# A change to a kernel

A Trainium2 kernel in Tile for eight cores. Each change is traced through the code before it is run; then its result is given, and at the end why.

## The inputs

From the reference program:

~~~python
kernel_name = 'mk_xattn_ffn_d1_seqx_r4_258176'
~~~

The reference program's inputs, by name, type and shape, before any split over the cores:

~~~text
x: bfloat16 [32, 100, 256]
ctx_1024: bfloat16 [32, 361, 256]
L0_xattn_Wq: bfloat16 [256, 256]
L0_xattn_bq: bfloat16 [256]
L0_xattn_Wk: bfloat16 [256, 256]
L0_xattn_bk: bfloat16 [256]
L0_xattn_Wv: bfloat16 [256, 256]
L0_xattn_bv: bfloat16 [256]
L0_xattn_gamma: bfloat16 [256]
L0_xattn_beta: bfloat16 [256]
L0_ffn_ln_g: bfloat16 [256]
L0_ffn_ln_b: bfloat16 [256]
L0_ffn_rW: bfloat16 [256, 8]
L0_ffn_rb: bfloat16 [8]
L0_ffn_W1: bfloat16 [8, 256, 512]
L0_ffn_b1: bfloat16 [8, 512]
L0_ffn_W2: bfloat16 [8, 512, 256]
L0_ffn_b2: bfloat16 [8, 256]
~~~

## The kernel

This version passes the check below.

~~~python
import itertools
from concourse import mybir
import concourse.bass as bass
from concourse.libnrt import (
    PhysicalAddress,
    get_dma_mask_from_physical,
    logical_to_physical_core_id,
)
F = mybir.ActivationFunctionType
A = mybir.AluOpType
X = mybir.AxisListType.X
BF = mybir.dt.bfloat16
F32 = mybir.dt.float32
I32 = mybir.dt.int32
EPS = 1e-5
NB, SQ, SK, D, H, DH, E, HF = 4, 100, 361, 256, 16, 16, 8, 512
T = NB * SQ
KW = 368
CORES = ("core_a", "core_b", "hbm")
def input_shard_spec():
    return {"x": (CORES, None, None), "ctx_1024": (CORES, None, None)}
def rows(t):
    return t[:].flatten_outer_dims()
def to_rank0(arm):
    rank = arm.logical % 8
    dst = logical_to_physical_core_id(arm.logical - rank, arm.node_id_4 & 1, trn_type="TRN2")
    pa = PhysicalAddress.from_phys(dst)
    assert pa.rid == arm.pa.rid
    masks = []
    for r in range(1, 8):
        src = logical_to_physical_core_id(arm.logical - rank + r, arm.node_id_4 & 1, trn_type="TRN2")
        masks.append(get_dma_mask_from_physical(src, dst))
    incs = sum(bin(m).count("1") for m in masks)
    return rank, pa, masks[rank - 1] if rank else 0, incs
def kernel(tc, ins, outs):
    nc = tc.nc
    with (
        tc.sbuf_pool(name="const", bufs=1) as cp,
        tc.sbuf_pool(name="work", bufs=2) as wk,
        tc.psum_pool(name="ps_st", bufs=2) as ps_st,
        tc.psum_pool(name="ps_mm", bufs=3) as ps_mm,
        tc.psum_pool(name="ps_av", bufs=1) as ps_av,
        tc.manual_schedule(engines={mybir.EngineType.Pool}),
    ):
        fast_path(tc, nc, ins, outs, cp, wk, ps_st, ps_mm, ps_av)
def fast_path(tc, nc, ins, outs, cp, wk, ps_st, ps_mm, ps_av):
    x = cp.tile([128, NB, D], BF, name="x")
    xin = rows(ins["x"])
    cT = [cp.tile([128, 2, KW], BF, name=f"cT{b}") for b in range(NB)]
    starts = [0, SK, 2 * SK, NB * SK - KW]
    ctx = rows(ins["ctx_1024"])
    wn = {n: cp.tile([128, 2, D], BF, name="wn" + n) for n in "qkv"}
    def load_x(b):
        n = 4 if b < NB - 1 else 3
        nc.sync.dma_start(out=x[0:32 * n, b, :], in_=bass.AP(tensor=xin.tensor, offset=b * SQ * D, ap=[[25 * D, n], [D, 32], [1, D]]))
        if n == 3:
            nc.sync.dma_start(out=x[96:121, b, :], in_=xin[NB * SQ - 25:NB * SQ, :])
            nc.sync.dma_start(out=x[121:128, b, :], in_=xin[0:7, :])
    def load_c(b):
        nc.sync.dma_start_transpose(out=cT[b][:], in_=ctx[starts[b]:starts[b] + KW, :])
    def load_w(n, eng):
        eng.dma_start(out=wn[n][:], in_=ins["L0_xattn_W" + n][:].rearrange("(c p) i -> p c i", p=128))
    vq = cp.tile([2, 128], BF, name="vq")
    load_x(0)
    load_w("q", nc.scalar)
    load_w("k", nc.scalar)
    load_c(0)
    dum = cp.tile([1, 2], F32, name="dum")
    ones = cp.tile([128, 128], BF, name="ones")
    nc.gpsimd.memset(ones[:], 1.0)
    ident = cp.tile([128, 128], BF, name="ident")
    nc.gpsimd.affine_select(out=ident[:], in_=ones[:], pattern=[[-1, 128]], compare_op=A.is_equal, fill=0.0, base=0, channel_multiplier=1)
    sel = cp.tile([128, 4, 25], BF, name="sel")
    nc.gpsimd.tensor_copy(sel[:], ident[:].rearrange("p (g r) -> p g r", r=32)[:, :, 0:25])
    mh = cp.tile([128, 2 * NB], F32, name="mh")
    nc.gpsimd.memset(mh[:], -0.5)
    mi = cp.tile([128, 4], I32, name="mi")
    nc.gpsimd.iota(mi[:], pattern=[[-16, 4]], base=64, channel_multiplier=1)
    nc.gpsimd.dma_start(out=vq[:], in_=ins["L0_xattn_bq"][:].rearrange("(c p) -> c p", p=128))
    nc.scalar.activation(dum[:], mh[0:1, 0:2], F.Exp)
    mv1 = cp.tile([128, NB, 2], F32, name="mv1")
    rs1 = cp.tile([128, NB], F32, name="rs1")
    dec = cp.tile([128, NB, D], BF, name="dec")
    def ln1(b):
        st = wk.tile([128, 6], F32, name="bst")
        nc.vector.bn_stats(st[:], x[:, b, :])
        nc.vector.bn_aggr(mv1[:, b, :], st[:])
        ve1 = wk.tile([128, 1], F32, name="ve1")
        nc.vector.tensor_scalar(ve1[:], mv1[:, b, 1:2], EPS, None, A.add)
        nc.gpsimd.tensor_tensor(rs1[:, b:b + 1], ve1[:], mh[:, 0:1], A.pow)
        nc.vector.tensor_scalar(dec[:, b, :], x[:, b, :], mv1[:, b, 0:1], rs1[:, b:b + 1], A.subtract, A.mult)
    mand = tc.manual_schedule(engines={mybir.EngineType.DVE})
    mand.__enter__()
    man = tc.manual_schedule(engines={mybir.EngineType.PE, mybir.EngineType.Activation})
    man.__enter__()
    mi2 = cp.tile([128, 4], I32, name="mi2")
    nc.vector.tensor_scalar(mi2[:], mi[:], 63, None, A.bitwise_and)
    mask4 = cp.tile([128, 4], F32, name="mask4")
    nc.vector.tensor_scalar(mask4[:], mi2[:], 16.0, None, A.is_lt)
    mask = cp.tile([128, 4, SQ], BF, name="mask")
    for m in range(4):
        nc.vector.tensor_scalar(mask[:, m, :], ones[:, 0:SQ], mask4[:, m:m + 1], None, A.mult)
    ln1(0)
    load_w("v", nc.sync)
    for b in range(1, NB):
        load_x(b)
        load_c(b)
    bv = cp.tile([128, D], BF, name="bv")
    gam = cp.tile([128, D], BF, name="gam")
    bet = cp.tile([128, D], BF, name="bet")
    rb = cp.tile([SQ, E], BF, name="rb")
    for t, n in ((bv, "L0_xattn_bv"), (bet, "L0_xattn_beta"), (gam, "L0_xattn_gamma"), (rb, "L0_ffn_rb")):
        nc.sync.dma_start(out=t[:], in_=ins[n][:].partition_broadcast(t.shape[0]))
    vr = cp.tile([36, 128], BF, name="vr")
    nc.sync.dma_start(out=vr[32:34, :], in_=ins["L0_ffn_ln_g"][:].rearrange("(c p) -> c p", p=128))
    nc.sync.dma_start(out=vr[34:36, :], in_=ins["L0_ffn_ln_b"][:].rearrange("(c p) -> c p", p=128))
    nc.sync.dma_start(out=vr[0:32, :], in_=ins["L0_ffn_b1"][:].rearrange("e (c p) -> (e c) p", p=128))
    rW = cp.tile([128, 2, E], BF, name="rW")
    nc.sync.dma_start(out=rW[:], in_=ins["L0_ffn_rW"][:].rearrange("(c p) e -> p c e", p=128))
    b2 = cp.tile([E, D], BF, name="b2")
    nc.sync.dma_start(out=b2[:], in_=ins["L0_ffn_b2"][:, :])
    w1 = [cp.tile([128, 4, 2, HF], BF, name=f"w1{h}") for h in range(2)]
    w2 = [cp.tile([128, 4, 4, D], BF, name=f"w2{h}") for h in range(2)]
    for h in range(2):
        es = slice(4 * h, 4 * h + 4)
        nc.sync.dma_start(out=w1[h][:], in_=ins["L0_ffn_W1"][es].rearrange("e (c p) f -> p e c f", p=128))
        nc.sync.dma_start(out=w2[h][:], in_=ins["L0_ffn_W2"][es].rearrange("e (c p) f -> p e c f", p=128))
    wT = {}
    def wtrans(n, eng):
        wT[n] = cp.tile([128, 2, D], BF, name="wT" + n)
        p = ps_mm.tile([128, 2, D], BF, name="mm")
        for i in range(2):
            for o in range(2):
                nc.tensor.transpose(p[:, i, 128 * o:128 * o + 128], wn[n][:, o, 128 * i:128 * i + 128], ident[:])
        eng(wT[n][:], p[:])
    wtrans("q", nc.vector.tensor_copy)
    qv = ps_mm.tile([128, 2], BF, name="mm")
    nc.tensor.transpose(qv[:], vq[:], ident[0:2, 0:2])
    bqT = cp.tile([128, 2], F32, name="bqT")
    nc.scalar.copy(bqT[:], qv[:])
    wtrans("k", nc.scalar.copy)
    vT = cp.tile([128, 36], F32, name="vT")
    b1c = lambda e, c: vT[:, 4 * e + c:4 * e + c + 1]
    bqc = lambda c: bqT[:, c:c + 1]
    lgc = lambda c: vT[:, 32 + c:33 + c]
    lbc = lambda c: vT[:, 34 + c:35 + c]
    def vecs():
        vps = ps_mm.tile([128, 36], BF, name="mm")
        nc.tensor.transpose(vps[:], vr[:], ident[0:36, 0:36])
        nc.vector.tensor_copy(vT[:], vps[:])
    kT = [cp.tile([128, 2, KW], BF, name=f"kT{b}") for b in range(NB)]
    unit = cp.tile([1, 4, 32], BF, name="unit")
    nc.gpsimd.memset(unit[:], 0.0)
    nc.gpsimd.memset(unit[:, :, DH:DH + 1], 1.0)
    va = [cp.tile([128, 3, H, 32], BF, name=f"va{b}") for b in range(NB)]
    for b in range(NB):
        nc.gpsimd.memset(va[b][:, :, :, DH:32], 0.0)
        nc.gpsimd.memset(va[b][:, :, :, DH:DH + 1], 1.0)
    NP = 8
    pts = [cp.tile([128, 3 * 800], BF, name=f"pt{i}") for i in range(NP)]
    io8 = cp.tile([SQ, E], F32, name="io8")
    io8i = cp.tile([SQ, E], I32, name="io8i")
    nc.gpsimd.iota(io8i[:], pattern=[[1, E]], base=0, channel_multiplier=0)
    nc.gpsimd.tensor_copy(io8[:], io8i[:])
    ee = cp.tile([SQ, NB], F32, name="ee")
    nc.gpsimd.memset(ee[:], 2.718281828459045)
    zz = cp.tile([E, 400], BF, name="zz")
    nc.gpsimd.memset(zz[:], 0.0)
    qm = [cp.tile([128, 2, 4, SQ], BF, name=f"qm{b}") for b in range(NB)]
    def qproj(b):
        dps = ps_mm.tile([128, 2, 128], BF, name="mm")
        for c in range(2):
            nc.tensor.transpose(dps[:, c, :], dec[:, b, 128 * c:128 * c + 128], ident[:])
        dT = wk.tile([128, 2, SQ], BF, name="dT")
        nc.vector.tensor_copy(dT[:].rearrange("p c (g r) -> p c g r", r=25), dps[:].rearrange("p c (g r) -> p c g r", r=32)[:, :, :, 0:25])
        yield
        qps = ps_mm.tile([128, 2, SQ], F32, name="mm")
        for o in range(2):
            for c in range(2):
                nc.tensor.matmul(qps[:, o, :], wT["q"][:, c, 128 * o:128 * o + 128], dT[:, c, :], start=c == 0, stop=c == 1)
        qs = wk.tile([128, 2, SQ], BF, name="qs")
        nc.vector.tensor_tensor(qs[:], qps[:], bqT[:].unsqueeze(2).to_broadcast([128, 2, SQ]), A.add)
        nc.vector.tensor_tensor(qm[b][:], qs[:].unsqueeze(2).to_broadcast([128, 2, 4, SQ]), mask[:].unsqueeze(1).to_broadcast([128, 2, 4, SQ]), A.mult)
        yield
    def qmask(b, r, o):
        return qm[b][r, o, :, :]
    rs3s = [cp.tile([128, 2], F32, name=f"rs3{b}") for b in range(NB)]
    def base(b):
        sc = wk.tile([128, 2], F32, name="sc")
        nc.gpsimd.tensor_scalar(sc[:, 0:1], rs3s[b][:, 0:1], 1.0, None, A.add)
        nc.gpsimd.tensor_tensor(sc[:, 1:2], rs3s[b][:, 0:1], mv3[:, b, 0:1], A.mult)
        nc.gpsimd.tensor_scalar(s0[:, b, :], x1[:, b, :], sc[:, 0:1], sc[:, 1:2], A.mult, A.subtract)
    xb = cp.tile([128, NB, D], F32, name="xb")
    x1 = cp.tile([128, NB, D], F32, name="x1")
    mv2 = cp.tile([128, NB, 2], F32, name="mv2")
    mv3 = cp.tile([128, NB, 2], F32, name="mv3")
    rcd = cp.tile([128, NB, H], F32, name="rcd")
    s0 = cp.tile([128, NB, D], BF, name="s0")
    lg = cp.tile([SQ, NB, E], F32, name="lg")
    zT = [cp.tile([128, 2, 2 * SQ], BF, name=f"zT{g}") for g in range(2)]
    def kproj(b):
        for o in range(2):
            kps = ps_mm.tile([128, KW], F32, name="mm")
            for c in range(2):
                nc.tensor.matmul(kps[:], wT["k"][:, c, 128 * o:128 * o + 128], cT[b][:, c, :], start=c == 0, stop=c == 1)
            nc.scalar.copy(kT[b][:, o, :], kps[:])
            yield
    def vproj(b):
        for c3 in range(3):
            vps = ps_mm.tile([128, D], F32, name="mm")
            for c in range(2):
                nc.tensor.matmul(vps[:], cT[b][:, c, 120 * c3:120 * c3 + 128], wT["v"][:, c, :], start=c == 0, stop=c == 1)
            nc.vector.tensor_tensor(va[b][:, c3, :, 0:DH], vps[:].rearrange("p (h d) -> p h d", h=H), bv[:].rearrange("p (h d) -> p h d", h=H), A.add)
            if c3 == 0 and b == NB - 1:
                nc.gpsimd.memset(va[b][0:KW - SK, 0, :, :], 0.0)
            yield
    def krows(b, c3):
        return 120 if c3 < 2 else (121 if b < NB - 1 else 128)
    def score(i):
        b, o, c3 = i // 6, i // 3 % 2, i % 3
        pt = pts[2 * b + o]
        st = ps_st.tile([128, 2, 512], F32, name="st")
        for j in range(2):
            r = slice(64 * j, 64 * j + 64)
            nc.tensor.matmul(st[:, j, 0:400], kT[b][r, o, 120 * c3:120 * c3 + 128], qmask(b, r, o), start=True, stop=True)
        nc.scalar.activation(pt[:, 800 * c3:800 * c3 + 800].rearrange("p (j n) -> p j n", j=2), st[:, :, 0:400], F.Exp)
    avs, tps = {}, {}
    def values(b, o):
        if o == 0:
            avs[b] = ps_av.tile([128, 512], F32, name="av")
            nc.tensor.matmul(avs[b][:, 4 * SQ:512], unit[:].rearrange("p g c -> p (g c)"), ones[0:1, 0:512 - 4 * SQ], start=True, stop=True)
        avp, pt = avs[b], pts[2 * b + o]
        for m in range(4):
            for c3 in range(3):
                k = krows(b, c3)
                for j in range(2):
                    g = 2 * o + j
                    c = 800 * c3 + 400 * j + 100 * m
                    nc.tensor.matmul(avp[32 * g:32 * g + 32, SQ * m:SQ * m + SQ], va[b][0:k, c3, 4 * g + m, :], pt[0:k, c:c + SQ], start=c3 == 0, stop=c3 == 2)
            if m % 2:
                yield
        if o:
            tp = tps[b] = wk.tile([128, H, 32], F32, name="tp")
            nc.vector.transpose(out=tp[:], in_=avp[:].rearrange("p (r j) -> p j r", j=H))
            nc.vector.reciprocal(rcd[:, b, :], tp[:, :, DH])
    def post(b):
        g, gb = divmod(b, 2)
        tp = tps[b]
        yield
        z = wk.tile([128, D], F32, name="z")
        nc.vector.tensor_tensor(z[:].rearrange("q (h d) -> q h d", h=H), tp[:, :, 0:DH], rcd[:, b, :].unsqueeze(2).to_broadcast([128, H, DH]), A.mult)
        r = wk.tile([128, D], F32, name="r")
        nc.vector.tensor_tensor(r[:], z[:], dec[:, b, :], A.add)
        st = wk.tile([128, 6], F32, name="bst")
        nc.vector.bn_stats(st[:], r[:])
        nc.vector.bn_aggr(mv2[:, b, :], st[:])
        ve = wk.tile([128, 1], F32, name="ve")
        nc.vector.tensor_scalar(ve[:], mv2[:, b, 1:2], EPS, None, A.add)
        rs = wk.tile([128, 1], F32, name="rs")
        nc.gpsimd.tensor_tensor(rs[:], ve[:], mh[:, 0:1], A.pow)
        yield
        n = wk.tile([128, D], F32, name="n")
        nc.vector.scalar_tensor_tensor(n[:], r[:], mv2[:, b, 0:1], gam[:], A.subtract, A.mult)
        nc.vector.scalar_tensor_tensor(x1[:, b, :], n[:], rs[:], xb[:, b, :], A.mult, A.add)
        yield
        st = wk.tile([128, 6], F32, name="bst")
        nc.vector.bn_stats(st[:], x1[:, b, :])
        nc.vector.bn_aggr(mv3[:, b, :], st[:])
        ve = wk.tile([128, 2], F32, name="ve3")
        nc.vector.tensor_scalar(ve[:, 0:1], mv3[:, b, 1:2], EPS, None, A.add)
        nc.vector.tensor_scalar(ve[:, 1:2], mv3[:, b, 1:2], 1.0 + EPS, EPS * EPS, A.mult, A.add)
        rs3 = rs3s[b]
        nc.gpsimd.tensor_tensor(rs3[:], ve[:], mh[:, 0:2], A.pow)
        yield
        zn = wk.tile([128, D], BF, name="zn")
        nc.vector.tensor_scalar(zn[:], x1[:, b, :], mv3[:, b, 0:1], rs3[:, 1:2], A.subtract, A.mult)
        yield
        zps = ps_mm.tile([128, 2, 128], BF, name="mm")
        for c in range(2):
            nc.tensor.transpose(zps[:, c, :], zn[:, 128 * c:128 * c + 128], ident[:])
        for c in range(2):
            nc.vector.tensor_scalar(zT[g][:, c, gb * SQ:(gb + 1) * SQ].rearrange("p (g r) -> p g r", r=25), zps[:, c, :].rearrange("p (g r) -> p g r", r=32)[:, :, 0:25], lgc(c), lbc(c), A.mult, A.add)
        yield
        lps = ps_mm.tile([SQ, E], F32, name="mm")
        for c in range(2):
            nc.tensor.matmul(lps[:], zT[g][:, c, gb * SQ:(gb + 1) * SQ], rW[:, c, :], start=c == 0, stop=c == 1)
        nc.vector.tensor_tensor(lg[:, b, :], lps[:], rb[:], A.add)
    wb = [cp.tile([128, 2, E, SQ], BF, name=f"wb{g}") for g in range(2)]
    wrT = [cp.tile([E, 2 * SQ], BF, name=f"wrT{g}") for g in range(2)]
    def route(g):
        bs = slice(2 * g, 2 * g + 2)
        m8 = wk.tile([SQ, 2, 8], F32, name="m8")
        ix = wk.tile([SQ, 2, 8], mybir.dt.uint32, name="ix")
        for i in range(2):
            nc.vector.max(m8[:, i, :], lg[:, 2 * g + i, :])
            nc.vector.max_index(ix[:, i, :], m8[:, i, :], lg[:, 2 * g + i, :])
        dl = wk.tile([SQ, 2], F32, name="dl")
        nc.vector.tensor_tensor(dl[:], m8[:, :, 1], m8[:, :, 0], A.subtract)
        e2 = wk.tile([SQ, 2], F32, name="e2")
        nc.gpsimd.tensor_tensor(e2[:], ee[:, 0:2], dl[:], A.pow)
        yield
        ixf = wk.tile([SQ, 2, 2], F32, name="ixf")
        nc.vector.tensor_copy(ixf[:], ix[:, :, 0:2])
        oh = wk.tile([SQ, 2, 2, E], F32, name="oh")
        for k in range(2):
            nc.vector.tensor_tensor(oh[:, k], io8[:].unsqueeze(1).to_broadcast([SQ, 2, E]), ixf[:, :, k:k + 1].to_broadcast([SQ, 2, E]), A.is_equal)
        dn = wk.tile([SQ, 2], F32, name="dn")
        nc.vector.tensor_scalar(dn[:], e2[:], 1.0, 1e-8, A.add, A.max)
        wt = wk.tile([SQ, 2, 2], F32, name="wt")
        nc.vector.reciprocal(wt[:, :, 0], dn[:])
        nc.vector.tensor_tensor(wt[:, :, 1], wt[:, :, 0], e2[:], A.mult)
        for k in range(2):
            nc.vector.tensor_tensor(oh[:, k], oh[:, k], wt[:, :, k:k + 1].to_broadcast([SQ, 2, E]), A.mult)
        wrt = wk.tile([SQ, 2, E], BF, name="wrt")
        nc.vector.tensor_tensor(wrt[:], oh[:, 0], oh[:, 1], A.add)
        yield
        wps = ps_mm.tile([E, 2, SQ], BF, name="mm")
        for i in range(2):
            nc.tensor.transpose(wps[:, i, :], wrt[:, i, :], ident[0:SQ, 0:SQ])
        nc.vector.tensor_copy(wrT[g][:], wps[:].rearrange("e b t -> e (b t)"))
        for i in range(2):
            yield
            for eh in range(2):
                wps = ps_mm.tile([128, 4, SQ], F32, name="mm")
                for e in range(4):
                    ex = 4 * eh + e
                    nc.tensor.matmul(wps[:, e, :], wrt[:, i, ex:ex + 1].to_broadcast([SQ, 128]), ident[0:SQ, 0:SQ], start=True, stop=True)
                (nc.scalar.copy if g == 0 else nc.vector.tensor_copy)(wb[g][:, i, 4 * eh:4 * eh + 4, :], wps[:])
    mine = [cp.tile([SQ, 2, D], BF, name=f"mine{g}") for g in range(2)]
    N = 2 * SQ
    accs, hids = {}, {}
    def up(k):
        g, e = divmod(k, E)
        hp = ps_st.tile([128, 2, 512], F32, name="st")
        hid = wk.tile([128, 4, N], BF, name="hid")
        for f in range(4):
            for c in range(2):
                nc.tensor.matmul(hp[:, f // 2, N * (f % 2):N * (f % 2) + N], w1[e // 4][:, e % 4, c, 128 * f:128 * f + 128], zT[g][:, c, :], start=c == 0, stop=c == 1)
        for f in range(4):
            nc.scalar.activation(hid[:, f, :], hp[:, f // 2, N * (f % 2):N * (f % 2) + N], F.Gelu, bias=b1c(e, f))
        hids[k] = hid
    def down(k):
        g, e = divmod(k, E)
        if e == 0:
            accs[g] = ps_mm.tile([128, 2, N], F32, name="mm")
            nc.tensor.matmul(accs[g][:], zz[:, 0:128], zz[:], start=True, stop=False, skip_group_check=True)
            for o in range(2):
                nc.tensor.matmul(accs[g][:, o, :], b2[:, 128 * o:128 * o + 128], wrT[g][:], start=False, stop=False, skip_group_check=True)
        hw = wk.tile([128, 4, N], BF, name="hw")
        nc.vector.tensor_tensor(hw[:].rearrange("p f (b t) -> p f b t", b=2), hids[k][:].rearrange("p f (b t) -> p f b t", b=2), wb[g][:, :, e, :].unsqueeze(1).to_broadcast([128, 4, 2, SQ]), A.mult)
        for f in range(4):
            for o in range(2):
                nc.tensor.matmul(accs[g][:, o, :], w2[e // 4][:, e % 4, f, 128 * o:128 * o + 128], hw[:, f, :], start=False, stop=e == E - 1 and f == 3, skip_group_check=True)
    def finish(g):
        oT = wk.tile([128, 2, N], BF, name="oT")
        nc.vector.tensor_copy(oT[:], accs[g][:])
        yield
        fps = ps_mm.tile([SQ, 2, D], F32, name="mm")
        for i in range(2):
            nc.tensor.matmul(fps[:, i, :], sel[:].rearrange("p g r -> p (g r)"), s0[:, 2 * g + i, :], start=True, stop=False)
            for o in range(2):
                nc.tensor.matmul(fps[:, i, 128 * o:128 * o + 128], oT[:, o, i * SQ:(i + 1) * SQ], ident[:], start=False, stop=o == 1)
        nc.vector.tensor_copy(mine[g][:], fps[:])
    every = [cp.tile([SQ, 8, 2 * D], BF, name=f"every{g}") for g in range(2)]
    out_v = outs[0][:].rearrange("(r g b) q d -> g q r b d", r=8, g=2)
    def exchange():
        with tc.collective(replica_groups=[list(range(8))], shared_outs=[e[:] for e in every], sems=2) as cc:
            for arm in tc.SwitchCoreId([mybir.EngineType.Pool, mybir.EngineType.SP], n=512):
                rank, pa, mask_, incs = to_rank0(arm)
                for g in range(2):
                    if rank:
                        cc.remote_dma(every[g][:, rank, :], mine[g][:].rearrange("q b d -> q (b d)"), remote_sem=cc.sems[g], pid=pa.pnc, routing_id=pa.rid, dma_engine_mask=mask_)
                    else:
                        nc.sync.dma_start(out=out_v[g][:, 0], in_=mine[g][:])
                if rank == 0:
                    cc.wait_entry_barrier(synchronizes=[])
                    for g in range(2):
                        cc.wait_inc(cc.sems[g], incs, acquire=[every[g][:, 1:8, :]])
                        for b in range(2):
                            nc.sync.dma_start(out=out_v[g][:, 1:8, b], in_=every[g][:, 1:8, b * D:(b + 1) * D])
    def run(*gens):
        for gen in gens:
            for _ in gen:
                pass
    def vtrans():
        wtrans("v", nc.vector.tensor_copy)
        yield
    run(qproj(0))
    run(kproj(0))
    score(0)
    man.__exit__(None, None, None)
    def feed(b):
        ln1(b)
        yield
        yield from qproj(b)
        yield from kproj(b)
    side = [(0, feed(1)), (0, vtrans()), (0, vproj(0)), (4, feed(2)), (4, values(0, 0)), (7, values(0, 1)), (7, vproj(1)), (8, feed(3)), (10, values(1, 0)),
            (13, values(1, 1)), (13, vproj(2)), (16, values(2, 0)), (16, vproj(3)), (19, values(2, 1))]
    units = (lo for lo, gen in side for _ in itertools.chain([0], gen))
    chains = (0 for gen in (post(0), post(1)) for _ in gen)
    need = next(units, 99)
    for i in range(24):
        if i:
            score(i)
        n = 0
        while n < 3 and need <= i:
            need = next(units, 99)
            n += 1
        if i == 8:
            mand.__exit__(None, None, None)
            vecs()
        if i == 7:
            for b in range(NB):
                nc.gpsimd.tensor_tensor(xb[:, b, :], x[:, b, :], bet[:], A.add)
        if i >= 9:
            with tc.high_priority():
                next(chains, None)
    run(units)
    with tc.high_priority():
        run(chains)
    with tc.high_priority():
        run(route(0))
    up(0)
    up(1)
    base(0)
    base(1)
    late = (0 for gen in (values(3, 0), post(2), values(3, 1), post(3), route(1)) for _ in gen)
    for k in range(2 * E):
        if k == E - 1:
            run(late)
            base(2)
            base(3)
        if 1 < k + 1 < 2 * E:
            up(k + 1)
        for _ in range(4):
            next(late, None)
        down(k)
        if k == E:
            f0 = finish(0)
            next(f0)
        if k == E + 1:
            run(f0)
    run(finish(1))
    exchange()
~~~

## The check

Each version is built for the chip and then run in the instruction-level simulator with its race detector on. The run must end, and the outputs must be finite and agree with the reference within bounds. A version can fail by a data race, a semaphore race, a deadlock, NaN or inf, wrong values, a read of memory that it has not written, or a refusal by the build. The simulator fills memory that was never written with NaN and refuses most reads of bytes that still belong to an earlier tile. Tile gives a tile its slot at its first write; tiles of one tag take their slots in the order in which the code first writes them, while other ready work may be reordered; a deadlock over slots is found when the kernel is built. The race detector takes semaphore waits and drains, with what follows from them, as order. Queue order serves between TensorE's matmuls and transposes, except in the row-tile case below; on another engine it does not order a compute instruction's write after an earlier compute instruction's read, whatever the distance. It also counts as data races, when nothing orders them, two engines on one PSUM bank and 32-partition quadrant, reads included; two matmuls from different row tiles of one tiling mode into one bank and quadrant; and two Pool instructions in which different Q7 cores both read or both write the same 16 partitions, the cores being counted from each operand's start partition. A wait on an engine's compute instruction covers its earlier compute instructions. Most reads of SBUF or PSUM bytes last written under another tensor's name are refused, padding included.

## Change 1, to the kernel above

~~~diff
--- before.py
+++ after.py
@@ -91,6 +91,8 @@
         nc.vector.tensor_scalar(dec[:, b, :], x[:, b, :], mv1[:, b, 0:1], rs1[:, b:b + 1], A.subtract, A.mult)
     mand = tc.manual_schedule(engines={mybir.EngineType.DVE})
     mand.__enter__()
+    wide = cp.tile([128, 512], BF, name="wide")
+    nc.vector.memset(wide[:], 0.0)
     man = tc.manual_schedule(engines={mybir.EngineType.PE, mybir.EngineType.Activation})
     man.__enter__()
     mi2 = cp.tile([128, 4], I32, name="mi2")
@@ -133,6 +135,9 @@
             for o in range(2):
                 nc.tensor.transpose(p[:, i, 128 * o:128 * o + 128], wn[n][:, o, 128 * i:128 * i + 128], ident[:])
         eng(wT[n][:], p[:])
+    warm = ps_st.tile([128, 2, 512], F32, name="st")
+    for i in range(8):
+        nc.tensor.matmul(warm[:, i % 2, :], wide[:, 0:128], wide[:], start=True, stop=True)
     wtrans("q", nc.vector.tensor_copy)
     qv = ps_mm.tile([128, 2], BF, name="mm")
     nc.tensor.transpose(qv[:], vq[:], ident[0:2, 0:2])
@@ -153,19 +158,11 @@
     nc.gpsimd.memset(unit[:], 0.0)
     nc.gpsimd.memset(unit[:, :, DH:DH + 1], 1.0)
     va = [cp.tile([128, 3, H, 32], BF, name=f"va{b}") for b in range(NB)]
-    for b in range(NB):
+    def vinit(b):
         nc.gpsimd.memset(va[b][:, :, :, DH:32], 0.0)
         nc.gpsimd.memset(va[b][:, :, :, DH:DH + 1], 1.0)
     NP = 8
     pts = [cp.tile([128, 3 * 800], BF, name=f"pt{i}") for i in range(NP)]
-    io8 = cp.tile([SQ, E], F32, name="io8")
-    io8i = cp.tile([SQ, E], I32, name="io8i")
-    nc.gpsimd.iota(io8i[:], pattern=[[1, E]], base=0, channel_multiplier=0)
-    nc.gpsimd.tensor_copy(io8[:], io8i[:])
-    ee = cp.tile([SQ, NB], F32, name="ee")
-    nc.gpsimd.memset(ee[:], 2.718281828459045)
-    zz = cp.tile([E, 400], BF, name="zz")
-    nc.gpsimd.memset(zz[:], 0.0)
     qm = [cp.tile([128, 2, 4, SQ], BF, name=f"qm{b}") for b in range(NB)]
     def qproj(b):
         dps = ps_mm.tile([128, 2, 128], BF, name="mm")
@@ -391,11 +388,22 @@
     man.__exit__(None, None, None)
     def feed(b):
         ln1(b)
+        next(late_pool)()
         yield
         yield from qproj(b)
         yield from kproj(b)
     side = [(0, feed(1)), (0, vtrans()), (0, vproj(0)), (4, feed(2)), (4, values(0, 0)), (7, values(0, 1)), (7, vproj(1)), (8, feed(3)), (10, values(1, 0)),
             (13, values(1, 1)), (13, vproj(2)), (16, values(2, 0)), (16, vproj(3)), (19, values(2, 1))]
+    late_pool = iter([lambda: vinit(1), lambda: vinit(2), lambda: vinit(3)])
+    vinit(0)
+    io8 = cp.tile([SQ, E], F32, name="io8")
+    io8i = cp.tile([SQ, E], I32, name="io8i")
+    nc.gpsimd.iota(io8i[:], pattern=[[1, E]], base=0, channel_multiplier=0)
+    nc.gpsimd.tensor_copy(io8[:], io8i[:])
+    ee = cp.tile([SQ, NB], F32, name="ee")
+    nc.gpsimd.memset(ee[:], 2.718281828459045)
+    zz = cp.tile([E, 400], BF, name="zz")
+    nc.gpsimd.memset(zz[:], 0.0)
     units = (lo for lo, gen in side for _ in itertools.chain([0], gen))
     chains = (0 for gen in (post(0), post(1)) for _ in gen)
     need = next(units, 99)
@@ -406,12 +414,11 @@
         while n < 3 and need <= i:
             need = next(units, 99)
             n += 1
+        if 8 <= i < 12:
+            nc.gpsimd.tensor_tensor(xb[:, i - 8, :], x[:, i - 8, :], bet[:], A.add)
         if i == 8:
             mand.__exit__(None, None, None)
             vecs()
-        if i == 7:
-            for b in range(NB):
-                nc.gpsimd.tensor_tensor(xb[:, b, :], x[:, b, :], bet[:], A.add)
         if i >= 9:
             with tc.high_priority():
                 next(chains, None)
@@ -422,14 +429,12 @@
         run(route(0))
     up(0)
     up(1)
-    base(0)
-    base(1)
     late = (0 for gen in (values(3, 0), post(2), values(3, 1), post(3), route(1)) for _ in gen)
     for k in range(2 * E):
         if k == E - 1:
             run(late)
-            base(2)
-            base(3)
+            for b in range(NB):
+                base(b)
         if 1 < k + 1 < 2 * E:
             up(k + 1)
         for _ in range(4):
~~~

### Trace

1. The diff, hunk by hunk.
   - `wide`, a [128, 512] bf16 const tile, is memset on VectorE right after `mand.__enter__()`.
   - `warm`, a `ps_st` tile of tag "st", takes eight matmuls of `wide` before `wtrans("q")`.
   - The `va` memset loop becomes `vinit(b)`; the `io8`, `io8i`, `ee` and `zz` blocks leave this place.
   - `feed(b)` gains `next(late_pool)()` after `ln1(b)`.
   - `late_pool`, `vinit(0)`, `io8`, `ee` and `zz` now come after `score(0)` and `man.__exit__`.
   - The four `xb` adds move from i == 7 to one each at i = 8 to 11.
   - `base(0)` and `base(1)` move from before the expert loop to k == 7.

2. Are the new operands legal? `nc.vector.memset(wide[:], 0.0)` writes SBUF, 1024 bytes per partition. Each matmul has K = 128, a stationary operand of 128 columns and 512 moving columns, and writes `warm[:, i % 2, :]`. That is 512 fp32, or 2 KiB. The Trainium skill's PSUM page limits one matmul output to one 2 KiB bank, and the two halves of `warm` are exactly two banks. The PSUM total stays 2×2 + 3 + 1 = 8 banks, because `warm` shares the tag "st". The const pool holds roughly 155 KB and the work pool roughly 22 KB, so one more KiB is far from the roughly 208 KiB usable.

3. Who writes `wide` before PE reads it? The memset is traced before the matmuls, so a semaphore carries the dependency. The memset has no inputs and heads the manual VectorE list, before `mi2`, which waits for Pool's iota. PE in its manual list starts with the warm matmuls, which need only this memset, so the two lists form no cycle.

4. Does the warm tile disturb the "st" slots? First writes come in code order: `warm` in slot 0, score(0) in slot 1, score(1) in slot 0, score(2) in slot 1. `warm` has no reader, so its release depends only on its eight PE writes.
   - Each warm matmul has `start=True, stop=True`; trips 0, 2, 4, 6 overwrite bank 0 and trips 1, 3, 5, 7 bank 1. Nothing accumulates across them.
   - score(1) writes columns 0:400 with `start=True`, which replaces the data. Its activation reads `st[:, :, 0:400]`, exactly those columns, so the leftover columns 400:512 stay unread.

5. Could a K = 128 warm matmul and a 64-row score matmul collide in one bank? score(1) waits on `kT` and `qm[0]`. `qm[0]` comes from VectorE reading `qps`, which PE wrote after the warm matmuls in its manual list. A wait on that later PE instruction covers the warm ones, so the writes are ordered by a real wait and not by queue position alone. Within a score, j = 0 and j = 1 go to different banks, as before.

6. Is each `va[b]` initialised before use, and in the right order? `late_pool` is bound before `next(units, 99)` first runs a feed; `feed` is a generator, so its body is not entered earlier. The consumption order in `side` is feed(1), feed(2), feed(3), giving vinit(1), vinit(2), vinit(3). Three lambdas meet three feeds, so the iterator does not run dry.
   - Batch 0: `vinit(0)` precedes the loop; vproj(0) and values(0, 0) follow.
   - Batch 1: vinit(1) is the first unit; vproj(1) comes at position seven.
   - Batch 3: vproj(3) ends its first chunk with `nc.gpsimd.memset(va[b][0:KW - SK, 0, :, :], 0.0)`, zeroing seven rows. A vinit(3) traced after that would restore the ones and count masked keys. feed(3), with threshold 8, is listed before vproj(3), with threshold 16, and units run in list order, so vinit(3) comes first on the manual Pool queue.

7. Pool hazards from the moved memsets. Both vinit memsets start at partition 0 over 128 partitions, so each Q7 core rewrites its own 16 partitions; the later seven-row memset also starts at 0. The Trainium skill's GPSIMD page says core k owns partitions 16k to 16k+15. VectorE writes columns 0:16 of each 32-column group and Pool columns 16:32, which are disjoint. The seven-row memset overlaps VectorE's columns but is traced after that write, so it gets a wait.

8. Do `io8`, `ee` and `zz` exist for their readers? They are read in `route(g)` and `down(k)`, first called after the 24-trip loop. Their names are bound and their writes traced before that loop. `io8` reads `io8i` on the same partitions of the same cores.

9. Does `post(b)` read `xb` after it is written? chains advances once per trip from i = 9. For post(0): i = 9 stops at the first yield, i = 10 at the yield after `rs`, and i = 11 runs `nc.vector.scalar_tensor_tensor(x1[:, b, :], n[:], rs[:], xb[:, b, :], ...)`. `xb[0]` is written at i = 8. post(0) has six yields, so at i = 15 it finishes and post(1) reaches its first yield; `x1[1]` comes at i = 17, against `xb[1]` at i = 9. post(2) and post(3) run in the expert loop, after i = 10 and 11. All four slices are traced before their reads.

10. Could the manual Pool order now deadlock? New order before feed(1)'s pow: vinit(0), io8, ee, zz, none of which waits on a later instruction. Then comes pow(1), which waits on `ve1` from VectorE. VectorE's list reaches `ve1` without needing a later Pool operation, and `dec[1]` follows pow(1). vinit(1) follows pow and so does not hold it up. The `xb` adds wait only for `x` and for `bet`, which the SP queue loads without a Pool dependency.

11. Moving base(0) and base(1). They read `rs3s[b]`, `mv3` and `x1`, each a const slice or tile per b with no rewrite. At k == 7, `run(late)` completes and then b = 0..3 fill `s0`; the "sc" ring of two slots is cycled on Pool itself. `s0` is first read in the second part of `finish(0)`, at k == 9 through `run(f0)`, and in `finish(1)` at the end. Could the Pool queue hold base(0) behind something that needs `fps`? The earlier Pool entries are the pows of post(2), post(3) and route(1), whose inputs are traced before `fps`. No circle forms.

12. Forecast. No fault is found. The riskiest new access is vinit(3) against the seven-row zeroing memset in vproj(3), closed by feed(3) preceding vproj(3) in `side`. Next is `warm` sharing "st" with the scores, closed by the `qm` wait and `start=True`. The remaining doubt is an unforeseen slot or builder effect of the unread PSUM tile. The expected outcome is a clean run with unchanged values.

Verdict before the run: it passes the check (chance of passing: 90 in 100).

### Result

The version passed the check.

## Why change 1 passed

A near version read memory that it had not written, or went out of bounds:

~~~text
concourse.bass_interp.WorkerFailure: Worker process crashed during simulation: 1 (exit code 1), 2 (exit code 1), 3 (exit code 1), 4 (exit code 1), 5 (exit code 1), 6 (exit code 1), 7 (exit code 1), 8 (exit code 1)
Worker 1 raised RuntimeError: Attempt to read data for sbuf tensor xb_250 (id: 70) accessed memory that's uninitialized
(The other workers' errors are in this exception's `raised`, and on stderr.)
~~~

From that version to this one:

~~~diff
--- before.py
+++ after.py
@@ -285,5 +285,4 @@
     wb = [cp.tile([128, 2, E, SQ], BF, name=f"wb{g}") for g in range(2)]
     wrT = [cp.tile([E, 2 * SQ], BF, name=f"wrT{g}") for g in range(2)]
-    cst = {}
     def route(g):
         bs = slice(2 * g, 2 * g + 2)
@@ -416,7 +415,6 @@
             need = next(units, 99)
             n += 1
-        if i == 12:
-            for b in range(NB):
-                nc.gpsimd.tensor_tensor(xb[:, b, :], x[:, b, :], bet[:], A.add)
+        if 8 <= i < 12:
+            nc.gpsimd.tensor_tensor(xb[:, i - 8, :], x[:, i - 8, :], bet[:], A.add)
         if i == 8:
             mand.__exit__(None, None, None)
~~~

The place that could most easily have broken is the moved `xb` add, because Tile orders a read only behind writes traced before it. `chains` first advances at i = 9. `post(0)` stops at its first yield there and at the yield after `rs` at i = 10. At i = 11 it runs the `scalar_tensor_tensor` that reads `xb[:, b, :]` for b = 0. In this version `if 8 <= i < 12:` writes `xb[0]` at i = 8, before that read. `xb[1]` is written at i = 9 and read at i = 17, and `xb[2]` and `xb[3]` are written at i = 10 and 11 for reads in the expert loop.

The near version wrote all four slices under `if i == 12:`, one trip after the read of `xb[0]`. That read then had no earlier writer to wait for, and the run ended with sbuf tensor `xb_250` "accessed memory that's uninitialized". The message names the tensor and not the instruction; `xb` is read only in `post`, and by the trip count only the read in `post(0)` is traced before i = 12. That an unwritten read is refused comes from the check's statement and the message; the order comes from the code. The dropped `cst = {}` is not used in any line printed.

The trace in hindsight. The forecast was right. Step 9 decided it: it counted the trips of `chains`, put the first read of `xb` at i = 11 and its write at i = 8, and so passed the very place where the near version failed. Step 12 ranked the seven-row memset and `warm` as the riskiest accesses instead, though step 9 had closed `xb`. The pass settles step 12's open doubt about the unread PSUM tile in the build and the simulator; it settles nothing about the chip. No step rested on left-out lines.

To carry over. When a producer is moved to a later trip of a loop that also advances generators, count the `next` calls to the first consuming yield segment and check that each slice is written in an earlier trip, or earlier in the same trip.
